# A change to a kernel

A Trainium2 kernel in Tile for eight cores. Each change is traced through the code before it is run; then its result is given, and at the end why.

## The inputs

From the reference program:

~~~python
kernel_name = 'mk_conv_seq_d2_conv_nchw256_r2_99af2b'
~~~

The reference program's inputs, by name, type and shape, before any split over the cores:

~~~text
x: bfloat16 [16, 128, 32, 32]
L0_conv_conv_w: bfloat16 [128, 128]
L0_conv_bn_gamma: bfloat16 [128]
L0_conv_bn_beta: bfloat16 [128]
L0_conv_convW_w: bfloat16 [128, 256, 3, 3]
L0_conv_convW_b: bfloat16 [128]
L0_conv_bnW_gamma: bfloat16 [128]
L0_conv_bnW_beta: bfloat16 [128]
L1_conv_W: bfloat16 [128, 128]
L1_conv_b: bfloat16 [128]
~~~

## The kernel

This version passes the check below.

~~~python
from concourse import bass, mybir
from concourse.libnrt import PhysicalAddress, logical_to_physical_core_id, get_dma_mask_from_physical
ALU = mybir.AluOpType
ACT = mybir.ActivationFunctionType
AX = mybir.AxisListType
BF = mybir.dt.bfloat16
F32 = mybir.dt.float32
POOL = mybir.EngineType.Pool
G = [list(range(8))]
NEG = -1.0e30
W36 = 36
WV = 34
KO = [4, 0, 1, 2, 3, 5, 6, 7, 8]
ROUNDS = [(0, 0, 8), (0, 8, 14), (1, 0, 7), (1, 7, 14), (1, 14, 22), (0, 14, 22), (0, 22, 32), (1, 22, 28), (1, 28, 32)]
GROUPS = [(0, 0, 14), (1, 0, 14), (1, 14, 22), (0, 14, 22), (0, 22, 32), (1, 22, 32)]
GRP = [0, 0, 1, 1, 2, 3, 4, 5, 5]
BANKS = [(0, 0, 16), (0, 16, 32), (1, 0, 16), (1, 16, 28), (1, 28, 32)]
I16 = mybir.dt.int16
def input_shard_spec():
    return {"x": (("core_a", "core_b", "hbm"), None, None, None)}
def _mask_count(m):
    return bin(m).count("1")
def kernel(tc, ins, outs):
    nc = tc.nc
    with tc.sbuf_pool(name="sb", bufs=1) as sb, tc.psum_pool(name="cv", bufs=1) as cvp, tc.psum_pool(name="rot", bufs=3) as rot:
        with tc.manual_schedule():
            _body(tc, nc, ins, outs[0], sb, cvp, rot)
def _body(tc, nc, ins, out, sb, cvp, rot):
    V, S, P, T = nc.vector, nc.scalar, nc.gpsimd, nc.tensor
    x = ins["x"]
    ov = out[:, :, :, :].rearrange("b c h w -> c b (h w)")
    def tl(shape, dt, name):
        return sb.tile(shape, dt, name=name)
    xin = [tl([128, 32, 32], BF, f"xin{i}") for i in range(2)]
    wxn = tl([128, 128, 9], BF, "wxn")
    wrn = tl([128, 128, 9], BF, "wrn")
    cwn = tl([128, 128], BF, "cwn")
    l1n = tl([128, 128], BF, "l1n")
    vecs = {n: tl([128, 1], BF, n) for n in ("g2", "g1", "be1", "be2")}
    b1m = tl([128, 128], BF, "b1m")
    ones = tl([128, 512], BF, "ones")
    ident = tl([128, 128], BF, "ident")
    g2f = tl([128, 1], F32, "g2f")
    sg = tl([128, 1], F32, "sg")
    g2a = tl([128, 1], F32, "g2a")
    gh = tl([128, 1], F32, "gh")
    bh = tl([128, 1], F32, "bh")
    bg = tl([128, 1], F32, "bg")
    l1a = tl([128, 128], BF, "l1a")
    ida = tl([128, 128], BF, "ida")
    eps1 = tl([128, 1], F32, "eps1")
    eps2 = tl([128, 1], F32, "eps2")
    dum = tl([128, 512], BF, "dum")
    dsc = tl([128, 1], F32, "dsc")
    wx = tl([128, 9, 128], BF, "wx")
    wr = tl([128, 9, 128], BF, "wr")
    cw = tl([128, 2, 128], BF, "cw")
    l1 = tl([128, 128], BF, "l1")
    lohi = tl([128, 2, 2, 512], BF, "lohi")
    junk = tl([128, 512], BF, "junk")
    junkv = tl([128, 512], BF, "junkv")
    st1 = tl([128, 2, 4], F32, "st1")
    bst = tl([128, 4, 6], F32, "bst")
    mv = tl([128, 4, 2], F32, "mv")
    sta1 = tl([128, 8, 8], F32, "sta1")
    tot1 = tl([128, 8], F32, "tot1")
    c1 = tl([128, 6, 4], F32, "c1")
    sbz = [tl([128, 4, 256], BF, f"sbz{i}") for i in range(2)]
    pq = [tl([128, 4, 256], BF, f"pq{i}") for i in range(2)]
    rt = [tl([128, 32, 32], BF, f"rt{i}") for i in range(2)]
    yp = tl([128, 68, W36], BF, "yp")
    med = tl([128, 66, 2, 16], BF, "med")
    km = tl([128, 20, WV], I16, "km")
    kt = tl([128, 20, WV], I16, "kt")
    kmed = tl([128, 18, 2, 16], I16, "kmed")
    kmm = tl([128, 18, 2, 16], I16, "kmm")
    st2 = tl([128, 2, 5], F32, "st2")
    sta2 = tl([128, 8, 10], F32, "sta2")
    c2 = tl([128, 9], F32, "c2")
    mr = [tl([128, r1 - r0, 2, 16], BF, f"mr{n}") for n, (i, r0, r1) in enumerate(ROUNDS)]
    rr = [tl([128, r1 - r0, 2, 16], BF, f"rr{n}") for n, (i, r0, r1) in enumerate(ROUNDS)]
    oc = [tl([128, 32 * (r1 - r0)], BF, f"oc{n}") for n, (i, r0, r1) in enumerate(GROUPS)]
    bigS = [tl([128, 3, 32 * (r1 - r0)], BF, f"bigS{n}") for n, (i, r0, r1) in enumerate(GROUPS)]
    bigX = [tl([128, 4, 32 * (r1 - r0)], BF, f"bigX{n}") for n, (i, r0, r1) in enumerate(GROUPS)]
    gsem = [(2 + 2 * n, 3 + 2 * n) for n in range(len(GROUPS))]
    nsem = 2 + 2 * len(GROUPS)
    cv = [cvp.tile([128, 16, 32], F32, name=f"cv{c}") for c in range(5)]
    def vec(eng, key, name):
        eng.dma_start(out=vecs[key][:], in_=ins[name][:].rearrange("(p f) -> p f", f=1))
    cww = ins["L0_conv_convW_w"][:, :, :, :].rearrange("o i kh kw -> o (i kh kw)")
    xs = x[:, :, :, :].rearrange("b c h w -> b c (h w)")
    nc.sync.dma_start(out=wxn[:].rearrange("p a b -> p (a b)"), in_=cww[:, 1152:2304])
    S.dma_start(out=cwn[:], in_=ins["L0_conv_conv_w"][:, :])
    nc.sync.dma_start(out=xin[0][:].rearrange("p h w -> p (h w)"), in_=xs[0])
    nc.sync.dma_start(out=xin[1][:].rearrange("p h w -> p (h w)"), in_=xs[1])
    V.memset(dsc[:], 1.0)
    S.activation(dsc[:], dsc[:], ACT.Sqrt)
    nc.sync.dma_start(out=wrn[:].rearrange("p a b -> p (a b)"), in_=cww[:, 0:1152])
    vec(S, "g2", "L0_conv_bnW_gamma")
    pid = nc.sync.partition_id()
    V.memset(dum[:].bitcast(mybir.dt.uint32), 0)
    V.memset(ones[:], 1.0)
    V.memset(eps1[:], 4.0e-5)
    V.memset(eps2[:], 1.0e-5)
    P.memset(b1m[:], 0.0)
    P.memset(ident[:], 0.0)
    P.affine_select(out=ident[:], in_=ident[:], compare_op=ALU.not_equal, fill=1.0, base=0,
                    pattern=[[-1, 128]], channel_multiplier=1)
    P.memset(yp[:, 0:68:67, :], NEG)
    P.memset(yp[:, 33:35, :], NEG)
    for i in range(2):
        P.memset(yp[:, 34 * i + 1:34 * i + 33, 16:18], NEG)
    vec(P, "g1", "L0_conv_bn_gamma")
    vec(P, "be1", "L0_conv_bn_beta")
    vec(P, "be2", "L0_conv_bnW_beta")
    P.dma_start(out=b1m[0:1, :], in_=ins["L1_conv_b"][:].rearrange("(a f) -> a f", a=1))
    P.dma_start(out=l1n[:], in_=ins["L1_conv_W"][:, :])
    for k in range(5):
        T.matmul(cv[0][:].rearrange("p r w -> p (r w)"), dum[:, 0:128], dum[:], start=True, stop=True)
    def transposes(pairs, ps=None):
        if ps is None:
            ps = rot.tile([128, 4, 128], F32, name="tps", tag="rot")[:]
        for j, (s, rhs) in enumerate(pairs):
            T.matmul(ps[:, j, :], s, rhs[:], start=True, stop=True)
        return ps
    def taps(c, src, w, first, last, n0=0, n1=9):
        i, a, b = BANKS[c]
        for n, k in list(enumerate(KO))[n0:n1]:
            dh, dw = k // 3 - 1, k % 3 - 1
            r0, r1 = max(a, -dh), min(b, 32 - dh)
            q0, q1 = max(0, -dw), min(32, 32 - dw)
            T.matmul(cv[c][:, r0 - a:r1 - a, q0:q1], w[:, n, :],
                     src[i][:, r0 + dh:r1 + dh, q0 + dw:q1 + dw],
                     start=(first and n == 0), stop=(last and n == 8))
    ps0 = transposes([(wxn[:, :, k], ident) for k in KO[0:4]])
    ps1 = transposes([(wxn[:, :, k], ident) for k in KO[4:8]])
    ps2 = transposes([(wxn[:, :, 8], ident), (cwn[:, :], ident)])
    S.activation(wx[:, 0:4, :], ps0, ACT.Copy)
    S.activation(cw[:, 0, :], ps2[:, 1, :], ACT.Copy)
    S.activation(cw[:, 1, :], ps2[:, 1, :], ACT.Copy, scale=-1.0)
    S.activation(wx[:, 4:8, :], ps1, ACT.Copy)
    S.activation(wx[:, 8:9, :], ps2[:, 0:1, :], ACT.Copy)
    for i in range(2):
        xr = xin[i][:].rearrange("p (r two) w -> p two r w", two=2)
        for t, op in ((0, ALU.add), (1, ALU.subtract)):
            V.tensor_tensor(lohi[:, t, i, :].rearrange("p (r w) -> p r w", w=32), xr[:, 0], xr[:, 1], op)
    V.tensor_copy(g2f[:], vecs["g2"][:])
    V.tensor_scalar(sg[:], g2f[:], 0.0, 2.0, ALU.is_ge, ALU.mult)
    V.tensor_scalar(sg[:], sg[:], -1.0, None, ALU.add)
    V.tensor_scalar(gh[:], vecs["g1"][:], 0.5, None, ALU.mult)
    V.tensor_scalar(bh[:], vecs["be1"][:], 0.5, None, ALU.mult)
    V.tensor_scalar(g2a[:], vecs["g2"][:], sg[:, 0:1], 1.0e-20, ALU.mult, ALU.max)
    taps(0, xin, wx, True, False, 0, 4)
    z = []
    for s in range(4):
        if s < 3:
            zb = rot.tile([128, 2, 256], F32, name="z", tag="rot")[:]
        else:
            zb = cv[4][:].rearrange("p r w -> p (r w)").rearrange("p (i f) -> p i f", i=2)
        t, neg = divmod(s, 2)
        lv = lohi[:, t].rearrange("p i (f two) -> p two (i f)", two=2)
        zf = zb.rearrange("p i f -> p (i f)")
        T.matmul(zf, cw[:, 0, :], lv[:, 0], start=True, stop=False)
        T.matmul(zf, cw[:, neg, :], lv[:, 1], start=False, stop=True)
        z.append(zb)
    def zf(s):
        return z[s].rearrange("p i f -> p (i f)")
    S.activation(junk[:], zf(1), ACT.Copy, scale=1.0 / 512, accum_out=st1[:, 0, 1:2])
    S.activation(junk[:], zf(1), ACT.Square, scale=512.0 ** -0.5, accum_out=st1[:, 1, 1:2])
    for s in (0, 2, 3):
        V.bn_stats(bst[:, s, :], zf(s))
    for s in (0, 2, 3):
        V.bn_aggr(mv[:, s, :], bst[:, s, :])
    V.tensor_copy(st1[:, 0, 0:4:2], mv[:, 0:4:2, 0])
    V.tensor_copy(st1[:, 0, 3:4], mv[:, 3, 0:1])
    for s in (0, 2, 3):
        V.scalar_tensor_tensor(st1[:, 1, s:s + 1], mv[:, s, 0:1], mv[:, s, 0:1], mv[:, s, 1:2], ALU.mult, ALU.add)
    V.reciprocal(bg[:], g2a[:])
    V.tensor_scalar(bg[:], bg[:], vecs["be2"][:], None, ALU.mult)
    shared = [sta1[:], sta2[:]] + [b[:] for b in bigS + bigX]
    with tc.collective(replica_groups=G, shared_outs=shared, sems=nsem + 1) as cc:
        sems = cc.sems
        inc = cc.remote_dma_broadcast_einops(sta1[:], st1[:].rearrange("p a b -> p (a b)"), remote_sem=sems[0], repeat="R p f -> S p R f", local_sem=sems[-1])
        cc.wait_inc(sems[0], inc, acquire=[sta1[:]])
        taps(0, xin, wx, True, False, 4, 9)
        def cvt(c):
            return cv[c][:].rearrange("p r w -> p (r w)").rearrange("p (j o) -> p j o", j=4)
        ps0 = transposes([(wrn[:, :, k], ident) for k in KO[0:4]], cvt(2))
        ps1 = transposes([(wrn[:, :, k], ident) for k in KO[4:8]], cvt(3))
        S.activation(wr[:, 0:4, :], ps0, ACT.Copy)
        S.activation(wr[:, 4:8, :], ps1, ACT.Copy)
        taps(1, xin, wx, True, False)
        taps(2, xin, wx, True, False)
        taps(3, xin, wx, True, False, 0, 6)
        V.tensor_reduce(tot1[:], sta1[:].rearrange("p r f -> p f r"), AX.X, ALU.add)
        V.tensor_tensor(c1[:, 0, :], tot1[:, 0:4], tot1[:, 0:4], ALU.mult)
        V.tensor_scalar(c1[:, 4, :], tot1[:, 0:4], gh[:, 0:1], -0.125, ALU.mult, ALU.mult)
        V.scalar_tensor_tensor(c1[:, 1, :], tot1[:, 4:8], 8.0, c1[:, 0, :], ALU.mult, ALU.subtract)
        V.tensor_scalar(c1[:, 1, :], c1[:, 1, :], 0.0, None, ALU.max)
        S.activation(c1[:, 2, :], c1[:, 1, :], ACT.Sqrt, bias=eps1[:, 0:1], scale=1.0 / 64)
        V.reciprocal(c1[:, 2, :], c1[:, 2, :])
        V.tensor_scalar(c1[:, 3, :], c1[:, 2, :], gh[:, 0:1], None, ALU.mult)
        for s in range(4):
            V.scalar_tensor_tensor(c1[:, 5, s:s + 1], c1[:, 2, s:s + 1], c1[:, 4, s:s + 1], bh[:], ALU.mult, ALU.add)
        def relu_in(i, k0, k1, s):
            f = slice(16 * k0, 16 * k1)
            S.activation(sbz[i][:, s, f], z[s][:, i, f], ACT.Relu, bias=c1[:, 5, s:s + 1], scale=c1[:, 3, s:s + 1])
        def idwt(E, i, k0, k1):
            f = slice(16 * k0, 16 * k1)
            E.tensor_tensor(pq[i][:, 0:2, f], sbz[i][:, 0:2, f], sbz[i][:, 2:4, f], ALU.add)
            E.tensor_tensor(pq[i][:, 2:4, f], sbz[i][:, 0:2, f], sbz[i][:, 2:4, f], ALU.subtract)
            rv = rt[i][:].rearrange("p (k rp) (j cp) -> p rp k j cp", rp=2, cp=2)[:, :, k0:k1]
            pv = pq[i][:].rearrange("p (rp t) (k j) -> p rp t k j", rp=2, j=16)[:, :, :, k0:k1]
            for rp in range(2):
                E.tensor_tensor(rv[:, rp, :, :, 0], pv[:, rp, 0], pv[:, rp, 1], ALU.add)
                E.tensor_tensor(rv[:, rp, :, :, 1], pv[:, rp, 0], pv[:, rp, 1], ALU.subtract)
        for k0, k1 in ((0, 9), (9, 16)):
            f = slice(16 * k0, 16 * k1)
            for s in range(3):
                relu_in(0, k0, k1, s)
            V.tensor_scalar(sbz[0][:, 3, f], z[3][:, 0, f], c1[:, 3, 3:4], c1[:, 5, 3:4], ALU.mult, ALU.add)
            V.tensor_scalar(sbz[0][:, 3, f], sbz[0][:, 3, f], 0.0, None, ALU.max)
            idwt(V, 0, k0, k1)
        for s in range(4):
            relu_in(1, 0, 16, s)
        idwt(V, 1, 0, 9)
        idwt(P, 1, 9, 16)
        ps2 = transposes([(wrn[:, :, 8], ident), (l1n[:, :], ident)])
        S.activation(wr[:, 8:9, :], ps2[:, 0:1, :], ACT.Copy)
        S.activation(l1[:], ps2[:, 1, :], ACT.Copy)
        def median(E, y, ws, dt, dst, n, sfx, E2=None, split=0, early=False, inter=False):
            m = {}
            for nm, sh in (("lo", [128, n, WV]), ("hi", [128, n, WV]), ("mn", [128, n, 2, WV]), ("mx", [128, n, 2, WV]),
                           ("md", [128, n, 2, WV]), ("tt", [128, n, 2, WV]), ("tp", [128, 2 * n, 16]), ("tq", [128, 2 * n, 16]),
                           ("ml", [128, 2 * n, 16]), ("mh", [128, 2 * n, 16]), ("p", [128, 2 * n, 2, 16]), ("q", [128, 2 * n, 2, 16]),
                           ("f", [128, 2 * n, 2, 16]), ("g", [128, 2 * n, 2, 16]), ("tm", [128, 2 * n, 2, 16])):
                m[nm] = tl(sh, dt, nm + sfx)
            rows = y[:, 1:1 + 2 * n, :].rearrange("p (k t) w -> p k t w", t=2)
            u = bass.AP(y.tensor, y.offset, [list(y.ap[0]), [2 * ws, n], [3 * ws, 2], [1, WV]])
            lob = m["lo"][:].unsqueeze(2).broadcast_to([128, n, 2, WV])
            hib = m["hi"][:].unsqueeze(2).broadcast_to([128, n, 2, WV])
            def cols(t, a, b):
                return m[t][:].rearrange("p k t w -> p (k t) w")[:, :, a:b]
            def third(t):
                a = m[t][:]
                return bass.AP(a.tensor, a.offset + 17, [list(a.ap[0]), [WV, 2 * n], [-16, 2], [1, 16]])
            def bc(t):
                return m[t][:].unsqueeze(2).broadcast_to([128, 2 * n, 2, 16])
            tt = E.tensor_tensor
            MN, MX = ALU.min, ALU.max
            tt(m["lo"][:], rows[:, :, 0, 0:WV], rows[:, :, 1, 0:WV], MN); yield 1
            tt(m["hi"][:], rows[:, :, 0, 0:WV], rows[:, :, 1, 0:WV], MX); yield 1
            tt(m["mn"][:], lob, u, MN); yield 1
            tt(m["tt"][:], hib, u, MN); yield 1
            tt(m["tp"][:], cols("mn", 0, 16), cols("mn", 18, 34), MX); yield 1
            tt(m["mx"][:], hib, u, MX); yield 1
            tt(m["md"][:], lob, m["tt"][:], MX); yield 1
            tt(m["tq"][:], cols("mx", 0, 16), cols("mx", 18, 34), MN); yield 1
            mid = {
                "p": lambda: tt(m["p"][:], bc("tp"), third("mn"), MX),
                "q": lambda: tt(m["q"][:], bc("tq"), third("mx"), MN),
                "mh": lambda: tt(m["mh"][:], cols("md", 0, 16), cols("md", 18, 34), MX),
                "ml": lambda: tt(m["ml"][:], cols("md", 0, 16), cols("md", 18, 34), MN),
                "tm": lambda: tt(m["tm"][:], bc("mh"), third("md"), MN),
            }
            for k in (("mh", "ml", "p", "q", "tm") if early else ("p", "mh", "q", "ml", "tm")):
                mid[k](); yield 1
            tt(m["f"][:], m["p"][:], m["q"][:], MX); yield 1
            tt(m["tm"][:], bc("ml"), m["tm"][:], MX); yield 1
            parts = [(a, b) for a, b in ((0, 2 * split), (2 * split, 2 * n)) if a < b]
            for a, b in parts if inter else [(0, 2 * n)]:
                tt(m["g"][:, a:b], m["p"][:, a:b], m["q"][:, a:b], MN); yield 1
                if inter:
                    tt(m["f"][:, a:b], m["f"][:, a:b], m["tm"][:, a:b], MN); yield 1
            for a, b in [] if inter else parts:
                tt(m["f"][:, a:b], m["f"][:, a:b], m["tm"][:, a:b], MN); yield 1
            tt = (E2 or E).tensor_tensor
            for a, b in ((0, 2 * split), (2 * split, 2 * n)):
                if a < b:
                    tt(dst[:, a:b], m["g"][:, a:b], m["f"][:, a:b], MX); yield 1
        def dmed(P0, P1, sfx, split=0, early=False):
            return median(V, yp[:, 2 * P0:2 * P1 + 2, :], W36, BF, med[:, 2 * P0:2 * P1], P1 - P0, sfx, None, split, early)
        def run(g, n=99):
            for _ in range(n):
                if next(g, 0) == 0:
                    return
        def evict(n):
            i, a, b = BANKS[n]
            dst = yp[:, 34 * i + 1 + a:34 * i + 1 + b, :]
            ypv = dst.rearrange("p r (t j) -> p r j t", t=2)[:, :, 0:16, :]
            src = cv[n][:, 0:b - a]
            S.activation(ypv, src.rearrange("p r (j t) -> p r j t", t=2), ACT.Identity, scale=sg[:, 0:1], accum_out=st2[:, 0, n:n + 1])
            S.activation(junk[:, 0:32 * (b - a)], src.rearrange("p r w -> p (r w)"), ACT.Square, scale=128.0, accum_out=st2[:, 1, n:n + 1])
        taps(0, rt, wr, False, True)
        for c in (1, 2):
            taps(c, rt, wr, False, True)
        taps(3, xin, wx, True, False, 6, 9)
        taps(3, rt, wr, False, True)
        taps(4, xin, wx, True, False)
        taps(4, rt, wr, False, True)
        wps = rot.tile([128, 512], F32, name="wps", tag="rot")
        pss = {}
        def pre_b(n):
            i, r0, r1 = ROUNDS[n]
            if 3 <= n < 7:
                ps = cv[n - 2][:].rearrange("p r w -> p (r w)")
            else:
                ps = rot.tile([128, 512], F32, name="l1ps", tag="rot")[:]
            pss[n] = ps[:, 0:32 * (r1 - r0)]
            T.matmul(pss[n], b1m[:], ones[:, 0:32 * (r1 - r0)], start=True, stop=False)
        for k in range(9):
            T.matmul(wps[:], dum[:, 0:128], dum[:], start=True, stop=True)
        for n in range(5):
            evict(n)
        for n in range(7):
            pre_b(n)
        mA, mB, mD1, mD2 = dmed(0, 7, "a", 0, True), dmed(17, 24, "b"), dmed(24, 28, "d"), dmed(28, 33, "e", 3)
        mC = median(P, kt[:], WV, I16, kmed[:], 9, "c", V, 4, False, True)
        ysrc = yp[:, 14:34, 0:WV].bitcast(I16)
        run(mA, 9)
        V.tensor_scalar(km[:], ysrc, 0, 32767, ALU.is_lt, ALU.mult)
        run(mA, 1)
        V.tensor_tensor(kt[:], ysrc, km[:], ALU.bitwise_xor)
        run(mA, 7)
        run(mB, 1)
        run(mA)
        run(mC, 8)
        inc = cc.remote_dma_broadcast_einops(sta2[:], st2[:].rearrange("p a b -> p (a b)"), remote_sem=sems[1], repeat="R p f -> S p R f", local_sem=sems[-1])
        cc.wait_inc(sems[1], inc, acquire=[sta2[:]])
        run(mC, 5)
        run(mB, 11)
        V.tensor_reduce(c2[:, 0:2], sta2[:].rearrange("p r (t c) -> p t r c", t=2), AX.XY, ALU.add)
        V.scalar_tensor_tensor(c2[:, 2:3], c2[:, 0:1], c2[:, 0:1], c2[:, 1:2], ALU.mult, ALU.min)
        V.tensor_scalar(c2[:, 3:4], c2[:, 1:2], 1.0 / 16384 ** 2, 1.0e-5, ALU.mult, ALU.add)
        S.activation(c2[:, 5:6], c2[:, 2:3], ACT.Sqrt, bias=c2[:, 3:4], scale=-1.0 / 16384 ** 2)
        V.tensor_scalar(c2[:, 4:5], c2[:, 0:1], -1.0 / 16384, None, ALU.mult)
        run(mB, 1)
        run(mD1, 1)
        V.reciprocal(c2[:, 7:8], c2[:, 5:6])
        V.scalar_tensor_tensor(c2[:, 6:7], c2[:, 5:6], bg[:, 0:1], c2[:, 4:5], ALU.mult, ALU.add)
        V.tensor_scalar(c2[:, 8:9], c2[:, 7:8], 316.23, g2a[:], ALU.min, ALU.mult)
        bb = c2[:, 6:7]
        def rsrc(n):
            i, r0, r1 = ROUNDS[n]
            return yp[:, 34 * i + 1 + r0:34 * i + 1 + r1, :].rearrange("p r (t j) -> p r t j", t=2)[:, :, :, 0:16]
        def mdve(n):
            i, r0, r1 = ROUNDS[n]
            V.tensor_scalar(mr[n][:], med[:, 34 * i + r0:34 * i + r1], bb, 0.0, ALU.add, ALU.max)
        def ract(n):
            S.activation(rr[n][:], rsrc(n), ACT.Relu, bias=bb)
        def mact(n):
            i, r0, r1 = ROUNDS[n]
            S.activation(mr[n][:], med[:, 34 * i + r0:34 * i + r1], ACT.Relu, bias=bb)
        ract(0)
        mdve(0)
        V.tensor_scalar(ida[:], ident[:], c2[:, 8:9], None, ALU.mult)
        V.tensor_scalar(l1a[:], l1[:], c2[:, 8:9], None, ALU.mult)
        mdve(1)
        ract(1)
        def flat(t):
            return t[:].rearrange("p r t j -> p (r t j)")
        def pre(n):
            i, r0, r1 = ROUNDS[n]
            T.matmul(pss[n], ida[:], flat(rr[n]), start=False, stop=False)
        def warm(k):
            for _ in range(k):
                T.matmul(cv[0][:].rearrange("p r w -> p (r w)"), dum[:, 0:128], dum[:], start=True, stop=True)
        def mm(n):
            T.matmul(pss[n], l1a[:], flat(mr[n]), start=False, stop=True)
        def cols(n):
            i, r0, r1 = ROUNDS[n]
            g0 = GROUPS[GRP[n]][1]
            return slice(32 * (r0 - g0), 32 * (r1 - g0))
        def ev(n):
            S.activation(oc[GRP[n]][:, cols(n)].rearrange("p (r j t) -> p r t j", j=16, t=2),
                         pss[n].rearrange("p (r t j) -> p r t j", t=2, j=16), ACT.Copy)
        N = len(ROUNDS)
        N = len(ROUNDS)
        M = len(GROUPS)
        linc = nc.gpsimd.remote_dma_broadcast_local_sem_inc
        def send(g):
            sS, sX = (sems[k] for k in gsem[g])
            for arm in tc.SwitchCoreId([POOL], n=512):
                rank = arm.logical % 8
                dst = logical_to_physical_core_id(arm.logical - rank, arm.node_id_4)
                if rank == 0:
                    tot = [0, 0]
                    for r in range(1, 8):
                        p = logical_to_physical_core_id(arm.logical + r, arm.node_id_4)
                        tot[r >= 4] += _mask_count(get_dma_mask_from_physical(p, dst))
                    cc.wait_inc(sS, tot[0], acquire=[bigS[g][:]])
                    cc.wait_inc(sX, tot[1], acquire=[bigX[g][:]])
                    if g == M - 1:
                        cc.wait_inc(sems[-1], 2 * linc, acquire_for_writing=[st1[:], st2[:]], block_collective=True)
                else:
                    m = get_dma_mask_from_physical(int(arm) % 128, dst)
                    pa = PhysicalAddress.from_phys(dst, node_id=arm.node_id_4)
                    o = bigS[g][:, rank - 1, :] if rank < 4 else bigX[g][:, rank - 4, :]
                    cc.remote_dma(o, oc[g][:], remote_sem=(sS if rank < 4 else sX),
                                  pid=pa.pnc, routing_id=pa.rid, dma_engine_mask=m, local_sem=sems[-1])
                    if g == M - 1:
                        cc.wait_inc(sems[-1], M * _mask_count(m) + 2 * linc,
                                    acquire_for_writing=[t[:] for t in oc] + [st1[:], st2[:]], block_collective=True)
        for n in (0, 1):
            pre(n)
            mm(n)
            ev(n)
        send(0)
        ract(2)
        ract(3)
        run(mC, 3)
        run(mB, 4)
        run(mD1, 1)
        run(mB)
        warm(3)
        for n in (2, 3):
            pre(n)
        warm(1)
        mact(2)
        mact(3)
        for n in (2, 3):
            mm(n)
            ev(n)
        send(1)
        ract(4)
        run(mC, 3)
        run(mD1, 15)
        run(mD2, 1)
        run(mD1)
        ract(5)
        ract(6)
        mact(4)
        warm(7)
        pre(4)
        mm(4)
        ev(4)
        send(2)
        def kmask(a, b):
            V.tensor_scalar(kmm[:, a:b], kmed[:, a:b], 0, 32767, ALU.is_lt, ALU.mult)
        def unkey(a, b):
            kv = [t[:].rearrange("p k t w -> p (k t w)")[:, 32 * a:32 * b] for t in (kmed, kmm)]
            V.tensor_tensor(med[:, 14 + a:14 + b].rearrange("p k t w -> p (k t w)").bitcast(I16), kv[0], kv[1], ALU.bitwise_xor)
        run(mD2, 1)
        run(mC, 1)
        run(mD2, 1)
        kmask(0, 8)
        run(mD2, 1)
        unkey(0, 8)
        mact(5)
        run(mC)
        run(mD2, 1)
        kmask(8, 18)
        unkey(8, 18)
        mact(6)
        run(mD2)
        pre_b(7)
        pre_b(8)
        pre(5)
        pre(6)
        warm(1)
        mm(5)
        ev(5)
        send(3)
        mm(6)
        ev(6)
        send(4)
        mdve(7)
        mdve(8)
        ract(7)
        ract(8)
        pre(7)
        pre(8)
        for n in (7, 8):
            mm(n)
            ev(n)
        send(5)
    with tc.If(pid == 0):
        for n, (i, r0, r1) in enumerate(GROUPS):
            fs = slice(32 * r0, 32 * r1)
            nc.sync.dma_start(out=ov[:, i, fs], in_=oc[n][:])
            nc.sync.dma_start(out=ov[:, 2 + i:8:2, fs], in_=bigS[n][:])
            nc.sync.dma_start(out=ov[:, 8 + i:16:2, fs], in_=bigX[n][:])
~~~

## The check

Each version is built for the chip and then run in the instruction-level simulator with its race detector on. The run must end, and the outputs must be finite and agree with the reference within bounds. A version can fail by a data race, a semaphore race, a deadlock, NaN or inf, wrong values, a read of memory that it has not written, or a refusal by the build. The simulator fills memory that was never written with NaN and refuses most reads of bytes that still belong to an earlier tile. Tile gives a tile its slot at its first write; tiles of one tag take their slots in the order in which the code first writes them, while other ready work may be reordered; a deadlock over slots is found when the kernel is built.

## Change 1, to the kernel above

~~~diff
--- before.py
+++ after.py
@@ -82,8 +82,8 @@
     oc = [tl([128, 32 * (r1 - r0)], BF, f"oc{n}") for n, (i, r0, r1) in enumerate(GROUPS)]
     bigS = [tl([128, 3, 32 * (r1 - r0)], BF, f"bigS{n}") for n, (i, r0, r1) in enumerate(GROUPS)]
     bigX = [tl([128, 4, 32 * (r1 - r0)], BF, f"bigX{n}") for n, (i, r0, r1) in enumerate(GROUPS)]
-    gsem = [(2 + 2 * n, 3 + 2 * n) for n in range(len(GROUPS))]
-    nsem = 2 + 2 * len(GROUPS)
+    gsem = [(2 * n + 2, 2 * n + 3) for n in range(len(GROUPS) - 1)] + [(0, 1)]
+    nsem = 2 * len(GROUPS)
     cv = [cvp.tile([128, 16, 32], F32, name=f"cv{c}") for c in range(5)]
     def vec(eng, key, name):
         eng.dma_start(out=vecs[key][:], in_=ins[name][:].rearrange("(p f) -> p f", f=1))
~~~

### Trace

1. The diff has one hunk of two lines. `gsem` changes from pairs (2,3),(4,5),(6,7),(8,9),(10,11),(12,13) to (2,3),(4,5),(6,7),(8,9),(10,11) and (0,1) for group 5. `nsem` falls from 14 to 12, so `sems=nsem + 1` asks for 13 instead of 15. Only semaphores are touched; no buffer, bank, tag or shape changes.

2. Index range. `len(GROUPS)` is 6, so `range(5)` gives n = 0..4 with a highest index of 2·4+3 = 11. Semaphores 0..11 plus the local one, `sems[-1]` = `sems[12]`, make 13. The count agrees with `nsem + 1`, and `sems[-1]` collides with no pair. No index is out of range.

3. Former users of 0 and 1. `sems[0]` carries the first statistics broadcast: `inc = cc.remote_dma_broadcast_einops(sta1[:], ..., remote_sem=sems[0], ...)` then `cc.wait_inc(sems[0], inc, acquire=[sta1[:]])`. `sems[1]` carries the second, into `sta2`. With the change, `send(5)` uses `sS = sems[0]` and `sX = sems[1]`: ranks 1..3 increment rank 0's `sems[0]`, ranks 4..7 increment its `sems[1]`, and rank 0 waits on both.

4. Arithmetic of the waits. By its name `wait_inc` takes an increment and not an absolute value; the code gives `sems[-1]` a final `M * _mask_count(m) + 2 * linc`, a sum over all local sends with no earlier wait on it, which fits either reading. On `sems[0]` at rank 0 the first wait is for inc, the second for `tot[0]`. Whether the helper accumulates the targets or clears after a wait is not printed. On ranks 1..7 the code has only one `wait_inc` on semaphore 0, as before. Under accumulation the second target is inc + `tot[0]`, which is reached exactly when both batches have landed.

5. Can a group-5 increment arrive at rank 0's `sems[0]` before rank 0's first wait is met? A sender r issues `send(5)` only after `ev(8)`, which needs `c2`, which needs `tensor_reduce` of `sta2`, acquired by `cc.wait_inc(sems[1], inc, acquire=[sta2[:]])`. That wait needs the second broadcast of all eight cores, rank 0 included. Rank 0's second broadcast sends `st2`, written by `evict`, whose banks hold convolutions of `rt`, which come from `relu_in` with `c1`, which comes from `sta1`, acquired after rank 0's wait on `sems[0]`. So every group-5 increment of `sems[0]` follows rank 0's first wait by a chain through semaphores. This holds on every schedule.

6. The same question for `sems[1]`. Ranks 4..7 add group-5 increments to rank 0's `sems[1]`. Rank 4 reaches `send(5)` once its own `sems[1]` wait is met; that requires all eight `st2` broadcasts to have landed at rank 4. It says nothing about when the broadcasts of, for example, rank 2 have landed at rank 0, nor that rank 0 has passed its own wait on `sems[1]`. Nothing from rank 0 after that wait goes to rank 4: groups 0..4 run only toward rank 0, and ranks 1..7 receive nothing from it. So rank 4's group-5 data can raise `sems[1]` while rank 0 still waits for `inc` there.

7. Does anything printed close that? Rank 4's own `send(0)` to `send(4)` wait on nothing that rank 0 sends after its wait on `sems[1]`; the last arm's `cc.wait_inc(sems[-1], ...)` at rank 4 covers its local completions and stands after the remote DMA. The rank-0 waits in `send(0)` to `send(4)` constrain only rank 0's GpSimd queue. Thus a slow rank 2 to rank 0 delivery, with rank 4 fast, lets different increments meet the first wait, and `sta2` could be read before it is whole. The Trainium skill's DMA page describes the same hazard when two DMAs in flight share one semaphore: the wait can pass on the later one's early completions.

8. Timing in practice: from the second broadcast to `send(5)` lies most of the median tail and five sends, so numbers would probably remain right in one run. The race detector judges ordering rather than time, however, and no order exists for `sems[1]`.

9. Deadlock: rank 0's waits in group 5 get their `tot` increments and the earlier ones; no cycle is made. Memory is unchanged, and `acquire=[bigS[g][:]]` still names the right tile.

10. Weighing: reuse of `sems[0]` is ordered by the second broadcast; reuse of `sems[1]` is not, since no message from rank 0 follows its second wait. A semaphore race is the forecast, with a pass possible only if the detector does not compare increments from other cores.

Verdict before the run: it fails with a semaphore race (chance of passing: 14 in 100).

### Result

The version failed with a semaphore race.

~~~text
concourse.bass_interp.WorkerRaceCondition: Worker process crashed during simulation: 1 (exit code 1)
Worker 1 raised bass_rust.SemaphoreRace: core 6 (I-3611) increments semaphore 102:collective_1_88 from 16 to 24 and is ordered neither after DVE (I-13906)'s wait for it >= 16 nor after core 0 (I-550) (incremented it to 2), core 1 (I-550) (incremented it to 4), core 4 (I-550) (incremented it to 6), core 2 (I-550) (incremented it to 8), core 6 (I-550) (incremented it to 10), core 5 (I-550) (incremented it to 12), core 3 (I-550) (incremented it to 14), core 7 (I-550) (incremented it to 16), which that wait counted: on hardware it may land first and be what that wait saw instead.
~~~

## Trying a fix

Steps 6 and 7 found this fault. Core 6's I-3611, raising semaphore 102 from 16 to 24, fits `send(5)` on `sems[1]`; the eight I-550 increments to 16 are the `st2` broadcast. A repair can move `sX` of group 5 elsewhere; `sems[0]`, ordered by step 5, may stay.

~~~diff
--- before.py
+++ after.py
@@ -83,6 +83,6 @@
     bigS = [tl([128, 3, 32 * (r1 - r0)], BF, f"bigS{n}") for n, (i, r0, r1) in enumerate(GROUPS)]
     bigX = [tl([128, 4, 32 * (r1 - r0)], BF, f"bigX{n}") for n, (i, r0, r1) in enumerate(GROUPS)]
-    gsem = [(2 * n + 2, 2 * n + 3) for n in range(len(GROUPS) - 1)] + [(0, 1)]
-    nsem = 2 * len(GROUPS)
+    gsem = [(2 * n + 2, 2 * n + 3) for n in range(len(GROUPS) - 1)] + [(0, 2 * len(GROUPS))]
+    nsem = 2 * len(GROUPS) + 1
     cv = [cvp.tile([128, 16, 32], F32, name=f"cv{c}") for c in range(5)]
     def vec(eng, key, name):
~~~

Group 5 now uses slots 0 and 12, and `sems[-1]` is slot 13 of 14, so nothing overlaps and one slot is still saved. Only the second broadcast counts on `sems[1]`. Every group 5 increment of `sems[0]` follows rank 0's first wait through rank 0's own `st2` broadcast. The remaining risk is a fault on `sems[0]` that the first message hid, such as the join's padding of arms with smaller totals; that padding should follow the statistics waits, so a pass is expected. Chance of passing: 85 in 100.

The patched version was refused by the build.

~~~text
(TensorTensor: I-542)Source Kernel "test_kernel:timed_kernel"File "kernel.py",line 251 [ERROR] [NCC_EBIR039] Integer operation min with dtype int16 not supported on Pool engine - This operation/dtype combination is not supported on Pool engine. Bitwise ops (and, or, xor, not) are only supported on DVE for 32-bit integers. abs_value_int is a unary op and not valid for TensorTensor.
~~~

### A second try, on top of the first

No race is reported now; the new message is a build refusal, NCC_EBIR039, which the race had likely hidden. It names I-542, a TensorTensor with `min` on int16 on Pool. `mC` is built as `median(P, kt[:], WV, I16, ...)`, and its first step, `tt(m["lo"][:], ..., MN)`, is such an operation; the rest of `mC` up to its `dst` writes repeats the pattern with min and max. Neither line of change 1 touches it. A repair has to take every int16 min and max off Pool. `dmed(7, 16, ...)` covers the same `yp` rows 14 to 33 and `med` rows 14 to 31, in the bf16 form on DVE that `mA`, `mB`, `mD1` and `mD2` use. The keys, masks and `bitwise_xor` calls then have no purpose, and the int16 DVE operations go with them.

~~~diff
--- before.py
+++ after.py
@@ -71,8 +71,4 @@
     yp = tl([128, 68, W36], BF, "yp")
     med = tl([128, 66, 2, 16], BF, "med")
-    km = tl([128, 20, WV], I16, "km")
-    kt = tl([128, 20, WV], I16, "kt")
-    kmed = tl([128, 18, 2, 16], I16, "kmed")
-    kmm = tl([128, 18, 2, 16], I16, "kmm")
     st2 = tl([128, 2, 5], F32, "st2")
     sta2 = tl([128, 8, 10], F32, "sta2")
@@ -316,11 +312,6 @@
             pre_b(n)
         mA, mB, mD1, mD2 = dmed(0, 7, "a", 0, True), dmed(17, 24, "b"), dmed(24, 28, "d"), dmed(28, 33, "e", 3)
-        mC = median(P, kt[:], WV, I16, kmed[:], 9, "c", V, 4, False, True)
-        ysrc = yp[:, 14:34, 0:WV].bitcast(I16)
-        run(mA, 9)
-        V.tensor_scalar(km[:], ysrc, 0, 32767, ALU.is_lt, ALU.mult)
-        run(mA, 1)
-        V.tensor_tensor(kt[:], ysrc, km[:], ALU.bitwise_xor)
-        run(mA, 7)
+        mC = median(V, yp[:, 14:34, :], W36, BF, med[:, 14:32], 9, "c", None, 4, False, True)
+        run(mA, 17)
         run(mB, 1)
         run(mA)
@@ -436,20 +427,11 @@
         ev(4)
         send(2)
-        def kmask(a, b):
-            V.tensor_scalar(kmm[:, a:b], kmed[:, a:b], 0, 32767, ALU.is_lt, ALU.mult)
-        def unkey(a, b):
-            kv = [t[:].rearrange("p k t w -> p (k t w)")[:, 32 * a:32 * b] for t in (kmed, kmm)]
-            V.tensor_tensor(med[:, 14 + a:14 + b].rearrange("p k t w -> p (k t w)").bitcast(I16), kv[0], kv[1], ALU.bitwise_xor)
         run(mD2, 1)
         run(mC, 1)
         run(mD2, 1)
-        kmask(0, 8)
         run(mD2, 1)
-        unkey(0, 8)
         mact(5)
         run(mC)
         run(mD2, 1)
-        kmask(8, 18)
-        unkey(8, 18)
         mact(6)
         run(mD2)
~~~

No int16 operation is left, and `mC` takes the same form as four medians on DVE. Its steps number 21: the runs of 8, 5, 3, 3 and 1 write rows 14 to 21 before `mact(5)`, and the last run writes the rest before `mact(6)`. Only unused tiles vanish, so space falls. Group 5 keeps its ordered slots 0 and 12. Another unsupported operation on Pool, or a hidden order fault on `sems[0]`, remains possible but less likely than a pass. Chance of passing: 82 in 100.

The patched version passed the check.

The patched version passed, in the check and not on a chip. Moving `sX` to slot 12 cures the race and gives up one of the two saved slots. The `mC` hunks give up its Pool work beside DVE; neither they nor the slot lines were simulated alone, since the build refused the first try before any simulation. "A repair has to take every int16 min and max off Pool" and "which the race had likely hidden" are false: the starting kernel passed with them, and building comes before simulation. Why that build refused them stays open.

## Why change 1 failed

The deciding rule is that a remote increment has to be ordered after the wait, or after the increments which that wait counted. It comes from the race message and the settled behaviour of waits for at least a count. Before the change, group 5 had slots 12 and 13 to itself, so nothing else could fill the count that guards `sta2`. `sems[0]` may stay shared, since rank 0's second broadcast follows its first wait.

The refusal in the first try has its own rule: that build does not accept an integer `min` of int16 on Pool. The lines of `mC` do contain one, but they stand unchanged in the starting kernel, which passed. The refusal therefore does not count against the semaphore patch, and the runs do not show what made the build refuse there.

On a chip the late increment would have to overtake a push by most of the median tail and five sends; the printed code shows no such delay, so only the checker objects (not run).

The trace in hindsight. The forecast was right, and by the right cause. Step 6 decided it: the wait on `sems[1]` at rank 4 says nothing about what has landed at rank 0, and nothing leaves rank 0 for the senders afterwards.

Step 7 is false in "constrain only rank 0's GpSimd queue": `wait_inc` by default holds no engine; later accesses of `bigS` and `bigX` wait. The finding does not rest on it.

The recounts in step 2 hold. The result settles step 10's doubt whether increments from other cores are compared. Step 5 is supported by the patched version, which keeps slot 0 for group 5. Step 4 left accumulation open, as the helper is unprinted. The trace did not consider the int16 operations on Pool, which the change does not touch.

To carry over. When a collective semaphore is reused for a later send, check that each sender's path to that send contains a message which the receiving core issued after its earlier wait on it, or that the send is ordered after every increment on the receiving core which that wait counted; the sender's own matching wait gives neither.
